# Corner summation of the deformable convolution: three fused multiply-add steps per item, two alternating PSUM accumulators, corner weights in SBUF, and a retimed index schedule

A Trainium2 kernel in raw Bass, reviewed for correctness before it was run.

## The reference

~~~python
import numpy as np
import jax
import jax.numpy as jnp
def _softmax(x, axis=-1):
    return jax.nn.softmax(x, axis=axis)
def _gelu(x):
    return jax.nn.gelu(x, approximate=True)
def _silu(x):
    return jax.nn.silu(x)
def _sigmoid(x):
    return jax.nn.sigmoid(x)
def _layernorm(x, axis=-1, eps=1e-05):
    m = jnp.mean(x, axis=axis, keepdims=True)
    v = jnp.var(x, axis=axis, keepdims=True)
    return (x - m) / jnp.sqrt(v + eps)
def _scatter_add(tgt, idx, src, axis=0):
    return tgt.at[idx].add(src)
def _segment_sum(src, seg, n):
    return jax.ops.segment_sum(src, seg, n)
kernel_name = 'mk_conv_preact_d2_conv_nchw256_r2_2fc7af'
def setup_inputs(seed: int=0):
    np.random.seed(seed)
    _w = jnp.asarray
    def _rec_inputs():
        import jax
        import jax.numpy as jnp
        _gk = jax.random.key(seed)
        x = 1.648e-05 + 1 * jax.random.normal(jax.random.fold_in(_gk, 1), (4, 128, 48, 48), jnp.float32)
        return x
    x = _rec_inputs()
    def _L0_conv_setup():
        import jax, jax.numpy as jnp
        import numpy as np
        from jax import lax
        B, CHI, CHO, H, W = (4, 128, 128, 48, 48)
        K = 9
        BN_EPS = 1e-05
        def _bilinear_gather(img, py, px):
            Hin, Win = (img.shape[1], img.shape[2])
            y0 = jnp.floor(py)
            x0 = jnp.floor(px)
            ly = py - y0
            lx = px - x0
            y0i = y0.astype(jnp.int32)
            x0i = x0.astype(jnp.int32)
            def corner(yi, xi, wgt):
                valid = (yi >= 0) & (yi < Hin) & (xi >= 0) & (xi < Win)
                yc = jnp.clip(yi, 0, Hin - 1)
                xc = jnp.clip(xi, 0, Win - 1)
                v = img[:, yc, xc]
                return v * (wgt * valid.astype(wgt.dtype))[None]
            return corner(y0i, x0i, (1 - ly) * (1 - lx)) + corner(y0i, x0i + 1, (1 - ly) * lx) + corner(y0i + 1, x0i, ly * (1 - lx)) + corner(y0i + 1, x0i + 1, ly * lx)
        def _forward(x, w_offset, b_offset, w_conv, b_conv, gamma, beta):
            om = lax.conv_general_dilated(x, w_offset, window_strides=(1, 1), padding=((1, 1), (1, 1)), dimension_numbers=('NCHW', 'OIHW', 'NCHW'))
            om = om + b_offset[None, :, None, None]
            dy = om[:, 0:2 * K:2]
            dx = om[:, 1:2 * K:2]
            mask = jax.nn.sigmoid(om[:, 2 * K:])
            ky, kx = jnp.meshgrid(jnp.arange(3), jnp.arange(3), indexing='ij')
            ky = ky.reshape(K).astype(x.dtype)
            kx = kx.reshape(K).astype(x.dtype)
            hh = jnp.arange(x.shape[2], dtype=x.dtype)
            ww = jnp.arange(x.shape[3], dtype=x.dtype)
            py = dy + (hh[None, :, None] + ky[:, None, None] - 1.0)[None]
            px = dx + (ww[None, None, :] + kx[:, None, None] - 1.0)[None]
            cols = jax.vmap(_bilinear_gather)(x, py, px)
            cols = cols * mask[:, None]
            wk = w_conv.reshape(w_conv.shape[0], w_conv.shape[1], K)
            out = jnp.einsum('bckhw,ock->bohw', cols, wk) + b_conv[None, :, None, None]
            mu = out.mean(axis=(0, 2, 3))
            var = out.var(axis=(0, 2, 3))
            xh = (out - mu[None, :, None, None]) * lax.rsqrt(var + BN_EPS)[None, :, None, None]
            y = gamma[None, :, None, None] * xh + beta[None, :, None, None]
            return jax.nn.relu(y)
        key = jax.random.key(seed)
        k1, k2, k3 = jax.random.split(key, 3)
        x = jax.random.normal(k1, (B, CHI, H, W), dtype=jnp.float32)
        w_offset = jax.random.normal(k2, (3 * K, CHI, 3, 3), dtype=jnp.float32) * 0.01
        b_offset = jnp.zeros((3 * K,), dtype=jnp.float32)
        fan_in = CHI * K
        w_conv = jax.random.normal(k3, (CHO, CHI, 3, 3), dtype=jnp.float32) / np.sqrt(fan_in)
        b_conv = jnp.zeros((CHO,), dtype=jnp.float32)
        gamma = jnp.ones((CHO,), dtype=jnp.float32)
        beta = jnp.zeros((CHO,), dtype=jnp.float32)
        return {'x': x, 'w_offset': w_offset, 'b_offset': b_offset, 'w_conv': w_conv, 'b_conv': b_conv, 'gamma': gamma, 'beta': beta}
    _L0_conv_all = _L0_conv_setup()
    _L0_conv_in = {k: v for k, v in _L0_conv_all.items() if k in ('w_offset', 'b_offset', 'w_conv', 'b_conv', 'gamma', 'beta')}
    del _L0_conv_all
    def _L1_conv_setup():
        import jax, jax.numpy as jnp
        import numpy as np
        STRIDE = (1, 1)
        PADDING = ((1, 1), (1, 1))
        DILATION = (1, 1)
        GROUPS = 1
        key = jax.random.key(seed)
        k1, k2, k3 = jax.random.split(key, 3)
        N, C_in, H, W = (32, 128, 32, 32)
        C_out, kH, kW = (128, 3, 3)
        x = jax.random.normal(k1, (N, C_in, H, W), dtype=jnp.float32)
        fan_in = C_in * kH * kW
        weight = jax.random.normal(k2, (C_out, C_in, kH, kW), dtype=jnp.float32) / np.sqrt(fan_in)
        bias = jax.random.normal(k3, (C_out,), dtype=jnp.float32) * 0.01
        return {'x': x, 'weight': weight, 'bias': bias}
    _L1_conv_all = _L1_conv_setup()
    _L1_conv_in = {k: v for k, v in _L1_conv_all.items() if k in ('weight', 'bias')}
    del _L1_conv_all
    return {'x': x, 'L0_conv_w_offset': _L0_conv_in['w_offset'], 'L0_conv_b_offset': _L0_conv_in['b_offset'], 'L0_conv_w_conv': _L0_conv_in['w_conv'], 'L0_conv_b_conv': _L0_conv_in['b_conv'], 'L0_conv_gamma': _L0_conv_in['gamma'], 'L0_conv_beta': _L0_conv_in['beta'], 'L1_conv_weight': _L1_conv_in['weight'], 'L1_conv_bias': _L1_conv_in['bias']}
def reference(x, L0_conv_w_offset, L0_conv_b_offset, L0_conv_w_conv, L0_conv_b_conv, L0_conv_gamma, L0_conv_beta, L1_conv_weight, L1_conv_bias):
    import jax
    import jax.numpy as jnp
    def _L0_conv_ref(x, w_offset, b_offset, w_conv, b_conv, gamma, beta):
        import jax, jax.numpy as jnp
        import numpy as np
        from jax import lax
        B, CHI, CHO, H, W = (4, 128, 128, 48, 48)
        K = 9
        BN_EPS = 1e-05
        def _bilinear_gather(img, py, px):
            Hin, Win = (img.shape[1], img.shape[2])
            y0 = jnp.floor(py)
            x0 = jnp.floor(px)
            ly = py - y0
            lx = px - x0
            y0i = y0.astype(jnp.int32)
            x0i = x0.astype(jnp.int32)
            def corner(yi, xi, wgt):
                valid = (yi >= 0) & (yi < Hin) & (xi >= 0) & (xi < Win)
                yc = jnp.clip(yi, 0, Hin - 1)
                xc = jnp.clip(xi, 0, Win - 1)
                v = img[:, yc, xc]
                return v * (wgt * valid.astype(wgt.dtype))[None]
            return corner(y0i, x0i, (1 - ly) * (1 - lx)) + corner(y0i, x0i + 1, (1 - ly) * lx) + corner(y0i + 1, x0i, ly * (1 - lx)) + corner(y0i + 1, x0i + 1, ly * lx)
        def _forward(x, w_offset, b_offset, w_conv, b_conv, gamma, beta):
            om = lax.conv_general_dilated(x, w_offset, window_strides=(1, 1), padding=((1, 1), (1, 1)), dimension_numbers=('NCHW', 'OIHW', 'NCHW'))
            om = om + b_offset[None, :, None, None]
            dy = om[:, 0:2 * K:2]
            dx = om[:, 1:2 * K:2]
            mask = jax.nn.sigmoid(om[:, 2 * K:])
            ky, kx = jnp.meshgrid(jnp.arange(3), jnp.arange(3), indexing='ij')
            ky = ky.reshape(K).astype(x.dtype)
            kx = kx.reshape(K).astype(x.dtype)
            hh = jnp.arange(x.shape[2], dtype=x.dtype)
            ww = jnp.arange(x.shape[3], dtype=x.dtype)
            py = dy + (hh[None, :, None] + ky[:, None, None] - 1.0)[None]
            px = dx + (ww[None, None, :] + kx[:, None, None] - 1.0)[None]
            cols = jax.vmap(_bilinear_gather)(x, py, px)
            cols = cols * mask[:, None]
            wk = w_conv.reshape(w_conv.shape[0], w_conv.shape[1], K)
            out = jnp.einsum('bckhw,ock->bohw', cols, wk) + b_conv[None, :, None, None]
            mu = out.mean(axis=(0, 2, 3))
            var = out.var(axis=(0, 2, 3))
            xh = (out - mu[None, :, None, None]) * lax.rsqrt(var + BN_EPS)[None, :, None, None]
            y = gamma[None, :, None, None] * xh + beta[None, :, None, None]
            return jax.nn.relu(y)
        return _forward(x, w_offset, b_offset, w_conv, b_conv, gamma, beta)
    def _L1_conv_ref(x, weight, bias):
        import jax, jax.numpy as jnp
        import numpy as np
        STRIDE = (1, 1)
        PADDING = ((1, 1), (1, 1))
        DILATION = (1, 1)
        GROUPS = 1
        y = jax.lax.conv_general_dilated(x, weight, window_strides=STRIDE, padding=PADDING, rhs_dilation=DILATION, dimension_numbers=('NCHW', 'OIHW', 'NCHW'), feature_group_count=GROUPS)
        return y + bias[None, :, None, None]
    def _gn(v, G=32, eps=1e-05):
        B_, C_, H_, W_ = v.shape
        g = v.reshape(B_, G, C_ // G, H_, W_)
        m = jnp.mean(g, axis=(2, 3, 4), keepdims=True)
        s = jnp.var(g, axis=(2, 3, 4), keepdims=True)
        return ((g - m) / jnp.sqrt(s + eps)).reshape(v.shape)
    def _ln_c(v, eps=1e-06):
        m = jnp.mean(v, axis=1, keepdims=True)
        s = jnp.var(v, axis=1, keepdims=True)
        return (v - m) / jnp.sqrt(s + eps)
    def _ln_t(v, eps=1e-05):
        m = jnp.mean(v, axis=-1, keepdims=True)
        s = jnp.var(v, axis=-1, keepdims=True)
        return (v - m) / jnp.sqrt(s + eps)
    def _to_tokens(v):
        B_, C_, H_, W_ = v.shape
        return v.reshape(B_, C_, H_ * W_).transpose(0, 2, 1)
    def _from_tokens(t, like):
        B_, C_, H_, W_ = like.shape
        return t.transpose(0, 2, 1).reshape(B_, C_, H_, W_)
    x = x + _L0_conv_ref(_gn(x), L0_conv_w_offset, L0_conv_b_offset, L0_conv_w_conv, L0_conv_b_conv, L0_conv_gamma, L0_conv_beta)
    x = x + _L1_conv_ref(_gn(x), L1_conv_weight, L1_conv_bias)
    return x
_drawn_inputs = setup_inputs
def setup_inputs(seed=0):
    import zlib
    import numpy as np
    out = dict(_drawn_inputs(seed))
    spreads = {'L0_conv_b_offset': (0.0, 0.1),
     'L0_conv_b_conv': (0.0, 0.8),
     'L0_conv_gamma': (1.0, 0.2),
     'L0_conv_beta': (0.0, 0.1)}
    factors = {'L1_conv_bias': 8.0}
    for name, (base, spread) in spreads.items():
        noise = np.random.default_rng([zlib.crc32(name.encode()), seed]).standard_normal(out[name].shape)
        drawn = base * np.exp(spread * noise) if base else spread * noise
        out[name] = jnp.asarray(drawn.astype(out[name].dtype))
    for name, factor in factors.items():
        out[name] = (out[name] * factor).astype(out[name].dtype)
    return out
~~~

## The kernel before

This version passed the check below.

Parts that the change does not touch are left out, as marked.

~~~python
import concourse.bass as bass
from concourse import mybir
from contextlib import ExitStack
F32 = mybir.dt.float32
I32 = mybir.dt.int32
ALU = mybir.AluOpType
ACT = mybir.ActivationFunctionType
P = 128
B, H, W = 4, 48, 48
HW = H * W
TAPS = 9
PW = W + 2
TILES = 3
CP = TILES * P
ROWS = CP // W
CHUNKS = HW // CP
ALL = B * CHUNKS
GROUP = 4
EPS = 1e-5
SIDE = H + 1
TABLE = SIDE * SIDE
ROUND = 12582912.0
NEWTON = 3
RSTEPS = 4 + 2 * NEWTON
STEPS = 6
BY_TILE = (0, ALL - 1)
TAP_SETS = ((0, 1, 2), (3, 4, 5), (6, 7, 8))
LAST_SETS = ((0, 1, 2), (3, 4, 5), (6, 7), (8,))
TILE_ROWS = 3
LEAD = 4
SUMS, TURNS = 5, 3
IMAGES = 2
def copy_lag(c):
    return 1 if c in BY_TILE else 2
def conv_lag(c):
    return 1 if c in BY_TILE else 2
SPREAD = {4: (0,), 5: (1,), 6: (2, 3), 7: (4, 5), 8: (6, 7)}
FIRST_SPREAD = {5: (0, 1), 6: (2, 3), 7: (4, 5), 8: (6, 7)}
LAST_TAPS = (8,)
def offset_taps(c, i):
    if c == 0 and i < 3:
        return 1, tuple(range(3 * i, 3 * i + 3))
    if i == 0 and c + 1 < ALL:
        return c + 1, LAST_TAPS
    spread = SPREAD if c else FIRST_SPREAD
    if c + 2 < ALL and i in spread:
        return c + 2, spread[i]
    return None, ()
SHIFT_SUMS = (2, 3, 4)
FIRST_TURN, FIRST_INDEX, FIRST_V_TURN, FIRST_V_COPY = 3, 4, 7, 8
OM_TURN, MASKS, OUT_COPY, V_TURN, V_COPY = 1, 3, 5, 6, 7
INDEX_SLOTS = {(2, 1): 1, (2, 2): 2, (2, 3): 3, (3, 0): 4, (3, 1): 5, (3, 2): 6, (3, 3): 7}
IDX_SLOT, WT_SLOT = (3, 0), (3, 3)
def items(c):
    if c not in BY_TILE:
        return [[(k, t) for t in range(TILES)] for k in range(TAPS)]
    return [[(k, t) for k in taps] for t in range(TILES) for taps in (LAST_SETS if (c, t) == (ALL - 1, TILES - 1) else TAP_SETS)]
def first_item(c):
    return sum(len(items(i)) for i in range(c))
def all_items():
    return [(c, i) for c in range(ALL) for i in range(len(items(c)))]
LAST_SUMS = len(all_items()) - 3
def last_use(c, unit):
    return next(i for i, units in enumerate(items(c)) if unit in units)
def item(c, i):
    return first_item(c) + i
def sums_at(c, i, slot=3):
    return 4 * item(c, i) + slot + 1
def turns_at(c, i):
    return item(c, i) + 1
def copies_at(c, i):
    return item(c, i) - copy_lag(c) + 1
def ready_sums(c):
    return sums_at(c - 1, *WT_SLOT)
def pos_step(part):
    return part * STEPS + 1
def landed(c, i):
    return 16 * sum(len(items(e)[i]) for e in range(c + 1) if i < len(items(e)))
TILE_ENDS = [(t + 1) * len(TAP_SETS) - 1 for t in range(TILES - 1)] + [len(items(ALL - 1)) - 1]
WARM_ITEMS = (4, 5, 6)
BANDS = 4
BR = H // BANDS
BP = BR * W
HB = BP // 2
HALF = W // 2
INV_EXTRA = (1, 3)
XN_PARTS = 3
X0 = tuple(range(CHUNKS + 1))
BAND_ORDER = (1, 0, 3, 2)
MIX = 4
def build(nc, x_d, tab_d, woff_d, wconv_d, w1_d, boff_d, par_d, grid_d, out_d):
    with ExitStack() as ctx:
        def sb(name, shape, dt=F32):
            return ctx.enter_context(nc.sbuf_tensor(name, shape, dt))
        def ps(name):
            return ctx.enter_context(nc.psum_tensor(name, [P, 512], F32))
        def sem(name):
            return ctx.enter_context(nc.semaphore(name))
# ... lines 99 to 102 left out
        mixed = g[:].rearrange("p k t q c -> p (k t q c)")[:, 0:MIX * PW * HALF].rearrange("p (m r w) -> p m r w", m=MIX, w=HALF)
        acc = sb("acc", [P, SUMS, TILES, P])
        cols = sb("cols", [P, TURNS, CP])
        woff = sb("woff", [P, TAPS, 27])
        wconv = sb("wconv", [P, TAPS, P])
# ... lines 108 to 116 left out
        gavg = sb("gavg", [P, P])
        om = sb("om", [27, CP])
        mask = sb("mask", [P, TILES, 9])
        pos = sb("pos", [P, TILES, 18])
        low = sb("low", [P, TILES, 18])
        less_frac = sb("less_frac", [P, TILES, 18])
        share = sb("share", [P, 2, 2, TILES, 9])
        edge = sb("edge", [P, TILES, 18])
        inside = sb("inside", [P, TILES, 18])
        vm = sb("vm", [P, TILES, 9])
        vsum = sb("vsum", [P, TILES, 9])
        vt = sb("vt", [9, CP])
        ut = sb("ut", [9, 2, P])
        my = sb("my", [P, 2, TILES, 9])
        row = sb("row", [P, TILES, 9])
        idx = sb("idx", [P, 2, TILES, 9], I32)
        wt0 = sb("wt0", [P, 2, TILES, 9])
        bst = sb("bst", [P, 2 * BANDS, 6])
        mv = sb("mv", [P, 2])
        dev = sb("dev", [P, 2])
        gscale = sb("gscale", [P, 2 * B])
        gshift = sb("gshift", [P, 2 * B, 17])
        ost = sb("ost", [P, ALL, 6])
        last_stats = sb("last_stats", [P, 15])
        omv = sb("omv", [P, 2])
        wz = sb("wz", [P, TILES, 9])
        rq = sb("rq", [P, 4])
        eps = sb("eps", [P, 1])
        std = sb("std", [P, 2 * B + 1])
        bna = sb("bna", [P, 4])
        OMT = ps("OMT")
        VU = ps("VU")
        TP = (ps("TP0"), ps("TP1"))
        CO = (ps("CO0"), ps("CO1"))
        PA = (ps("PA0"), ps("PA1"))
        first = PA[0][:, 0:CP].rearrange("p (u c) -> p u c", c=P)
        wt = PA[1][:, 0:2 * 4 * TILES * 9].rearrange("p (n q t k) -> p n q t k", n=2, q=4, k=9)
        OM, OT = OMT[0:27, 0:CP], OMT[:, CP:CP + 96]
        VT, UT = VU[0:9, 0:CP], VU[0:9, CP:CP + P]
        MX = ((OMT, VU, *TP), (*CO, *PA))
        x0_in = [sem(f"x0{i}_in") for i in range(CHUNKS)]
        xr_in = [sem(f"x{b}_in") for b in range(1, B)]
        wo_in = sem("wo_in")
        gr_in = sem("gr_in")
        wc_in = sem("wc_in")
        w1_in = sem("w1_in")
        consts = sem("consts")
        stats_in = sem("stats_in")
        dev_ready = sem("dev_ready")
        group_sums = sem("group_sums")
        gn_ready = sem("gn_ready")
        group_terms = sem("group_terms")
# ... lines 169 to 181 left out
        gathered = [sem(f"gathered{i}") for i in range(max(len(items(c)) for c in range(ALL)))]
        scaled = sem("scaled")
        sum_step = sem("sum_step")
        turned = sem("turned")
        copied = sem("copied")
# ... lines 187 to 230 left out
        def _(sp):
            for i in range(0, CHUNKS, 2):
                sp.dma_start(x[:, X0[i] * CP:X0[i + 1] * CP], x_d[:, 0, X0[i] * CP:X0[i + 1] * CP]).then_inc(x0_in[i], 16)
            sp.dma_start(woff[:], woff_d).then_inc(wo_in, 16)
            sp.dma_start(boff[:], boff_d).then_inc(wo_in, 16)
# ... lines 236 to 248 left out
        def _(pl):
            xn4 = xn[:].rearrange("p (b r) w -> p b r w", b=IMAGES)
            pl.memset(wz[:], 0.0).then_inc(consts, 1)
            pl.memset(eps[:], EPS).then_inc(consts, 1)
            pl.memset(last_stats[:, 0:1], float(B * HW - 2 * P)).then_inc(consts, 1)
            pl.memset(gshift[:], 0.0).then_inc(consts, 1)
            pl.memset(gavg[:], 1.0 / GROUP).then_inc(consts, 1)
            pl.memset(ident[:], 0.0).then_inc(consts, 1)
            gv = gavg[:].rearrange("p (a b) -> p a b", b=GROUP)
            pl.wait_ge(consts, 5)
            pl.affine_select(out=gv, in_=gv, compare_op=ALU.is_ge, fill=0.0, base=0,
                             pattern=[[-GROUP, P // GROUP], [0, GROUP]], channel_multiplier=1).then_inc(consts, 1)
            pl.wait_ge(consts, 7)
            pl.affine_select(out=gv, in_=gv, compare_op=ALU.is_ge, fill=0.0, base=GROUP - 1,
                             pattern=[[GROUP, P // GROUP], [0, GROUP]], channel_multiplier=-1).then_inc(consts, 1)
            pl.affine_select(out=ident[:], in_=ident[:], compare_op=ALU.not_equal, fill=1.0, base=0,
                             pattern=[[-1, P]], channel_multiplier=1).then_inc(consts, 1)
            pl.memset(xn4[:, :, 0:PW:PW - 1, :], 0.0).then_inc(consts, 1)
            pl.memset(xn4[:, :, 1:1 + H, 0:PW:PW - 1], 0.0).then_inc(consts, 1)
            for c in range(ALL):
                if c < 2:
                    pl.wait_ge(idx_ready, 2 * c + 1)
                else:
                    pl.wait_ge(sum_step, sums_at(c - 1, *IDX_SLOT))
                for i, units in enumerate(items(c)):
                    if c == 0 and i == len(TAP_SETS):
                        pl.wait_ge(idx_ready, 2)
                    if c:
                        used = max(last_use(c - 1, unit) for unit in units)
                        if i < len(items(c - 1)):
                            used = max(used, i)
                        if first_item(c - 1) + used > first_item(c) + i - LEAD:
                            pl.wait_ge(sum_step, (first_item(c - 1) + used + 1) * 4)
                    if first_item(c) + i >= LEAD:
                        pl.wait_ge(turned, first_item(c) + i - LEAD + 1)
                    for k, t in units:
                        pl.indirect_dma_start(
                            out=g[:, k, t].rearrange("p q c -> p (q c)"), out_offset=None, in_=tab_d,
                            in_offset=bass.IndirectOffsetOnAxis(ap=idx[:, c % 2, t, k:k + 1], axis=0),
                        ).then_inc(gathered[i], 16)
            def add(b):
                for j in range(0, BANDS, 2):
                    pl.wait_ge(relued, b * BANDS + (BAND_ORDER.index(j) + 1))
                    add_band(pl, b, j).then_inc(added, 1)
            def mix_band(b, h):
                pl.wait_ge(normed, b * BANDS + (h + 1))
                if b:
                    pl.wait_ge(conv1, MIX * ((b - 1) * BANDS + min(h + 2, BANDS)))
                for m in range(MIX):
                    mix(pl, b, h, m).then_inc(mixed_ready, 1)
            add(0)
            for b in range(B - 1):
# ... lines 301 to 308 left out
        def _(pe):
# ... lines 310 to 315 left out
            def shift_sums(b, taps=range(TAPS)):
# ... lines 317 to 320 left out
                if taps[-1] == TAPS - 1:
                    last.then_inc(u_summed, 1)
            def warm_up(n, bank=PA[0]):
                for _ in range(n):
                    nc.tensor.matmul(bank[:, 0:P], gavg[:], gavg[:], start=True, stop=True)
            def offset_conv(c, taps=range(TAPS), first=0, rows=ROWS):
                row = c // CHUNKS % IMAGES * PW + c % CHUNKS * ROWS + first
                for k in taps:
# ... lines 329 to 331 left out
                if taps[-1] == TAPS - 1 and c < 2:
                    last.then_inc(om_ready, 1)
            def turn_offsets(tiles=range(TILES)):
                for t in tiles:
# ... lines 336 to 340 left out
            def turn_v(c):
                if c < 2:
                    pe.wait_ge(v_ready, c + 1)
                else:
                    pe.wait_ge(sum_step, sums_at(c - 1, V_TURN, 0))
                for t in range(TILES):
                    last = nc.tensor.transpose(VT[:, t * P:(t + 1) * P], vsum[:, t, :], ident[:])
                if c == 0:
                    last.then_inc(v_turned, 1)
            def conv_shift(c, t, lo, hi):
                if c == ALL - 1 and t == 2:
                    pe.wait_ge(out_copied, 1)
                elif c == ALL - 1 and t == 1:
                    pe.wait_ge(copied, copies_at(c, 1))
                elif c > 1:
                    pe.wait_ge(copied, copies_at(c - 1, OUT_COPY))
                pe.wait_ge(u_copied, c // CHUNKS + 1)
                if c < 2:
                    pe.wait_ge(v_copied, c + 1)
                else:
                    pe.wait_ge(copied, copies_at(c - 1, V_COPY))
                nc.tensor.matmul(co_bank(c, t)[:, lo:hi], ut[:, c // CHUNKS % 2, :], vt[:, lo:hi], start=True, stop=False)
            def conv_item(c, i):
                units = items(c)[i]
                s = first_item(c) + i
                runs = [(k, t, P) for k, t in units] if c in BY_TILE else [(units[0][0], 0, CP)]
                if i == 0:
                    pe.wait_ge(wcs_ready, c // CHUNKS + 1)
                for n, (k, t, size) in enumerate(runs):
                    if k == 0:
                        conv_shift(c, t, t * P, t * P + size)
                    if n == 0:
                        pe.wait_ge(copied, s + 1)
                    last = nc.tensor.matmul(co_bank(c, t)[:, t * P:t * P + size], wcs[:, c // CHUNKS % 2, k, :], cols[:, s % TURNS, n * P:n * P + size],
                                            start=False, stop=(k == TAPS - 1))
                if c == ALL - 1 and i in TILE_ENDS:
                    last.then_inc(conved, 1)
            def turn_item(c, i):
                units = items(c)[i]
                s = first_item(c) + i
                pe.wait_ge(sum_step, (s + 1) * 4)
                if c in BY_TILE and s > 1:
                    pe.wait_ge(copied, s - 1)
                for n in range(len(units)):
                    last = nc.tensor.transpose(TP[s % 2][:, n * P:(n + 1) * P], acc[:, s % SUMS, n, :], ident[:])
                last.then_inc(turned, 1)
            pe.wait_ge(consts, 8)
            warm_up(14)
            group_mean(0)
            warm_up(2)
            group_var(0)
            warm_up(7)
            pe.wait_ge(wo_in, 32)
            pe.wait_ge(xn_ready, 1)
            offset_conv(0, first=0, rows=TILE_ROWS)
            pe.wait_ge(consts, 9)
            turn_first_offsets(0, (0,))
            pe.wait_ge(mask_ready, 1)
            pe.wait_ge(xn_ready, 2)
            offset_conv(0, first=TILE_ROWS, rows=ROWS - TILE_ROWS)
            turn_first_offsets(1, (1, 2))
            pe.wait_ge(wc_in, 32)
# ... lines 403 to 453 left out
            def layer1_band(n, h, stats=None):
                if n > 1:
                    pe.wait_ge(finished, 2 * (n - 1))
                for m in range(MIX):
# ... lines 458 to 461 left out
                    for ky in range(3):
                        w = (w1_rows[:, ky, 0], w_plus[:, ky], w_minus[:, ky], w1_rows[:, ky, 2])[m]
                        r = h * BR + ky
                        last = nc.tensor.matmul(MX[h % 2][m][:, 0:HB], w, mixed[:, m, r:r + BR, :], start=(ky == 0), stop=(ky == 2))
                    last.then_inc(conv1, 1)
                    if stats is not None and m == 0:
                        group_mean(stats)
# ... lines 469 to 478 left out
        def _(act):
            def norm_xn(b, part):
                first, last = (((0, TILE_ROWS + 1), (TILE_ROWS + 1, ROWS + 1), (ROWS + 1, H)) if b == 0 else ((0, ROWS + 1), (ROWS + 1, H)))[part]
                act.wait_ge(gn_ready, b + 1)
                nc.scalar.activation(interior(xn, b % IMAGES * PW + 1 + first, last - first), rows_of(x, b * HW + first * W, (last - first) * W),
                                     ACT.Identity, scale=scale_of(b), bias=shift_of(b)).then_inc(xn_ready, 1)
            def scale_weights(b):
                act.wait_ge(gn_ready, b + 1)
# ... lines 487 to 489 left out
                nc.scalar.activation(wcs[:, b % 2].rearrange("p k c -> p (k c)"), wconv[:].rearrange("p k c -> p (k c)"),
                                     ACT.Copy, scale=scale_of(b)).then_inc(wcs_ready, 1)
            def copy_u(b):
                act.wait_ge(u_summed, b + 1)
                nc.scalar.activation(ut[:, b % 2, :], UT, ACT.Copy).then_inc(u_copied, 1)
            def copy_offsets(lo=0, hi=CP):
                return nc.scalar.activation(om[:, lo:hi], OM[:, lo:hi], ACT.Identity, bias=boff[:])
            def masks(lo=0, hi=TILES):
                return nc.scalar.activation(mask[:, lo:hi], OT.rearrange("p (t n) -> p t n", n=32)[:, lo:hi, 18:27], ACT.Sigmoid)
            def copy_first_offsets(part, lo=0, hi=CP):
                act.wait_ge(om_ready, part + 1)
                copy_offsets(lo, hi).then_inc(om_copied, 1)
# ... lines 502 to 508 left out
            def copy_v(c):
                if c == 0:
                    act.wait_ge(v_turned, 1)
                else:
                    act.wait_ge(turned, turns_at(c - 1, FIRST_V_TURN if c == 1 else V_TURN))
                last = nc.scalar.activation(vt[:], VT, ACT.Copy)
                if c < 2:
                    last.then_inc(v_copied, 1)
            def copy_cols(c, i):
                size = len(items(c)[i]) * P
                s = first_item(c) + i
                act.wait_ge(turned, s + 1)
                nc.scalar.activation(cols[:, s % TURNS, 0:size], TP[s % 2][:, 0:size], ACT.Copy).then_inc(copied, 1)
            def copy_out_tile(t):
                lo, hi = t * P, (t + 1) * P
                act.wait_ge(conved, t + 1)
                nc.scalar.activation(o[:, (ALL - 1) * CP + lo:(ALL - 1) * CP + hi], co_bank(ALL - 1, t)[:, lo:hi],
                                     ACT.Identity, bias=params[:, 0:1]).then_inc(out_copied, 1)
            def copy_out(c):
                act.wait_ge(turned, turns_at(c + 1, conv_lag(c + 1) - 1))
                nc.scalar.activation(o[:, c * CP:(c + 1) * CP], CO[c % 2][:, 0:CP], ACT.Identity, bias=params[:, 0:1])
            def scale_item(c, i):
                act.wait_ge(gathered[i], landed(c, i))
                s = first_item(c) + i
                if 0 < s < LAST_SUMS:
                    act.wait_ge(sum_step, 4 * s)
                for n, (k, t) in enumerate(items(c)[i]):
                    last = nc.scalar.activation(first[:, n] if s < LAST_SUMS else g[:, k, t, 0, :], g[:, k, t, 0, :], ACT.Copy, scale=wt0[:, c % 2, t, k:k + 1])
                last.then_inc(scaled, 1)
            for i in range(1, CHUNKS, 2):
                act.dma_start(x[:, X0[i] * CP:X0[i + 1] * CP], x_d[:, 0, X0[i] * CP:X0[i + 1] * CP]).then_inc(x0_in[i], 16)
            act.wait_ge(consts, 2)
            nc.scalar.activation(mask[:, 0, 0:1], wz[:, 0, 0:1], ACT.Sqrt, bias=eps[:])
            deviation_of(0)
            act.wait_ge(consts, 11)
            norm_xn(0, 0)
            nc.scalar.activation(mask[:, 2], wz[:, 2], ACT.Sigmoid).then_inc(warm, 1)
            norm_xn(0, 1)
            act.wait_ge(wo_in, 32)
            copy_first_offsets(0, 0, TILE_ROWS * W)
            first_masks(0, 0, 1)
            norm_xn(0, 2)
            copy_first_offsets(1, TILE_ROWS * W, CP)
            first_masks(1, 1, TILES)
            copy_u(0)
# ... lines 554 to 559 left out
            for c in range(ALL):
# ... lines 561 to 563 left out
                if c < 2:
                    act.wait_ge(wt_ready, c + 2)
                else:
                    act.wait_ge(sum_step, ready_sums(c))
                for k in range(1 if c == 0 else 0, len(items(c))):
                    scale_item(c, k)
                    if c and ahead and k == OM_TURN:
                        act.wait_ge(turned, turns_at(c, 0))
                        copy_offsets()
                    if c and ahead and k == MASKS:
                        act.wait_ge(turned, turns_at(c, OM_TURN))
                        act.wait_ge(sum_step, sums_at(c, 2, 1))
                        masks()
                    if c and k == (1 if c in BY_TILE else OUT_COPY):
# ... lines 578 to 604 left out
            def relu(b):
                for j in BAND_ORDER:
                    ob = o[:, b * HW + j * BP:b * HW + (j + 1) * BP]
                    nc.scalar.activation(ob, ob, ACT.Relu, scale=bna[:, 0:1], bias=bna[:, 1:2]).then_inc(relued, 1)
            def normalise(b):
                act.wait_ge(gn_ready, b + B + 1)
                for h in range(BANDS):
# ... lines 612 to 617 left out
                    nc.scalar.activation(interior(xn, b % IMAGES * PW + first + 1, last - first), rows_of(x, b * HW + first * W, (last - first) * W),
                                         ACT.Identity, scale=scale_of(b + B), bias=shift_of(b + B)).then_inc(normed, 1)
            act.wait_ge(bn_terms, 7)
            nc.scalar.activation(std[:, 2 * B:], omv[:, 1:2], ACT.Sqrt, bias=eps[:]).then_inc(std_ready, 1)
# ... lines 622 to 627 left out
        def _(dve):
            def rsqrt(n, out, var):
                done = [0]
                def step(ins):
                    done[0] += 1
                    ins.then_inc(rsqrt_step, 1)
# ... lines 634 to 647 left out
            def deviation(n):
                dve.wait_ge(group_sums, 2 * n + 1)
                dve.wait_ge(group_terms, 2 * n + 1)
                nc.vector.tensor_tensor(dev[:, 0:1], mv[:, 0:1], group_stats(n)[:, 0:1], ALU.subtract).then_inc(dev_ready, 1)
                dve.wait_ge(dev_ready, n + 1)
                nc.vector.scalar_tensor_tensor(dev[:, 1:2], dev[:, 0:1], dev[:, 0:1], mv[:, 1:2], ALU.mult, ALU.add).then_inc(group_terms, 1)
# ... lines 654 to 666 left out
            def statistics(b):
                for j in range(CHUNKS):
                    if b == 0 and j in X0:
                        dve.wait_ge(x0_in[X0.index(j)], 16)
                    nc.vector.bn_stats(bst[:, j, :], x[:, b * HW + j * CP:b * HW + (j + 1) * CP]).then_inc(stats_in, 1)
                stats_done[0] += CHUNKS
                aggregate(CHUNKS)
            def indices(c, part, lo=0, hi=TILES):
# ... lines 675 to 681 left out
                nc.vector.scalar_tensor_tensor(low[:, n], ot[:, n, 0:18], -0.5, grid[:, j, n], ALU.add, ALU.add)
                nc.vector.scalar_tensor_tensor(pos[:, n], grid[:, j, n], -ROUND, ot[:, n, 0:18], ALU.add, ALU.add).then_inc(index_step, 1)
                dve.wait_ge(index_step, s + 1)
                nc.vector.tensor_scalar(low[:, n], low[:, n], ROUND - 1.0, ROUND + H - 1.0, ALU.max, ALU.min)
                nc.vector.tensor_scalar(pos[:, n], pos[:, n], -1.0, float(H), ALU.max, ALU.min).then_inc(index_step, 1)
                dve.wait_ge(index_step, s + 2)
                nc.vector.tensor_scalar(row[:, n], low[:, n, 0:9], -ROUND, float(SIDE), ALU.add, ALU.mult).then_inc(index_step, 1)
                if whole:
                    nc.vector.tensor_scalar(edge[:], pos[:], -1.0, float(H), ALU.mult, ALU.add)
                dve.wait_ge(index_step, s + 3)
                nc.vector.scalar_tensor_tensor(idx[:, c % 2, n], low[:, n, 9:18], float(b * TABLE + SIDE + 1) - ROUND, row[:, n], ALU.add, ALU.add).then_inc(idx_ready, 1)
                nc.vector.scalar_tensor_tensor(less_frac[:, n], low[:, n], -ROUND, pos[:, n], ALU.add, ALU.subtract).then_inc(index_step, 1)
                dve.wait_ge(index_step, s + 4)
                nc.vector.tensor_scalar(share[:, 0, :, n], by_axis, 1.0, None, ALU.add)
                last = nc.vector.tensor_scalar(share[:, 1, :, n], by_axis, -1.0, None, ALU.mult)
                if whole:
                    last = nc.vector.scalar_tensor_tensor(inside[:], pos[:], 1.0, edge[:], ALU.add, ALU.min)
                last.then_inc(index_step, 1)
                dve.wait_ge(mask_ready, part + 1)
                dve.wait_ge(index_step, s + 5)
                last = nc.vector.tensor_tensor(my[:, :, n], share[:, :, 0, n], mask[:, n].unsqueeze(1).to_broadcast([P, 2, hi - lo, 9]), ALU.mult)
                if whole:
                    last = nc.vector.scalar_tensor_tensor(vm[:], inside[:, :, 0:9], 1.0, mask[:], ALU.min, ALU.mult)
                last.then_inc(index_step, 1)
                dve.wait_ge(index_step, s + 6)
                flat = "p a t k -> p a (t k)"
                size = (hi - lo) * 9
                nc.vector.tensor_tensor(wt[:, c % 2, :, n].rearrange("p (a b) t k -> p a b (t k)", b=2),
                                        my[:, :, n].rearrange(flat).unsqueeze(2).to_broadcast([P, 2, 2, size]),
                                        share[:, :, 1, n].rearrange(flat).unsqueeze(1).to_broadcast([P, 2, 2, size]), ALU.mult)
                last = nc.vector.tensor_tensor(wt0[:, c % 2, n], my[:, 0, n], share[:, 0, 1, n], ALU.mult)
                last.then_inc(wt_ready, 1)
                if whole:
                    if c:
                        dve.wait_ge(v_turned, c)
                    nc.vector.scalar_tensor_tensor(vsum[:], inside[:, :, 9:18], 1.0, vm[:], ALU.min, ALU.mult).then_inc(v_ready, 1)
            def later_indices(c, step):
                b, j = divmod(c, CHUNKS)
                ot = OT.rearrange("p (t n) -> p t n", n=32)
                by_axis = less_frac[:].rearrange("p t (x k) -> p x t k", x=2)
                flat = "p a t k -> p a (t k)"
                size = TILES * 9
                if step == 1:
                    dve.wait_ge(turned, turns_at(c - 1, OM_TURN))
                    nc.vector.scalar_tensor_tensor(low[:], ot[:, :, 0:18], -0.5, grid[:, j], ALU.add, ALU.add)
                    nc.vector.scalar_tensor_tensor(pos[:], grid[:, j], -ROUND, ot[:, :, 0:18], ALU.add, ALU.add)
                elif step == 2:
                    nc.vector.tensor_scalar(low[:], low[:], ROUND - 1.0, ROUND + H - 1.0, ALU.max, ALU.min)
                    nc.vector.tensor_scalar(pos[:], pos[:], -1.0, float(H), ALU.max, ALU.min)
                elif step == 3:
                    nc.vector.tensor_scalar(row[:], low[:, :, 0:9], -ROUND, float(SIDE), ALU.add, ALU.mult)
                    nc.vector.tensor_scalar(edge[:], pos[:], -1.0, float(H), ALU.mult, ALU.add)
                elif step == 4:
                    dve.wait_ge(sum_step, sums_at(c - 1, 2, 3))
                    nc.vector.scalar_tensor_tensor(idx[:, c % 2], low[:, :, 9:18], float(b * TABLE + SIDE + 1) - ROUND, row[:], ALU.add, ALU.add)
                    nc.vector.scalar_tensor_tensor(less_frac[:], low[:], -ROUND, pos[:], ALU.add, ALU.subtract)
                elif step == 5:
                    nc.vector.tensor_scalar(share[:, 0], by_axis, 1.0, None, ALU.add)
                    nc.vector.tensor_scalar(share[:, 1], by_axis, -1.0, None, ALU.mult)
                    nc.vector.scalar_tensor_tensor(inside[:], pos[:], 1.0, edge[:], ALU.add, ALU.min)
                elif step == 6:
                    dve.wait_ge(copied, copies_at(c - 1, MASKS))
                    nc.vector.tensor_tensor(my[:], share[:, :, 0], mask[:].unsqueeze(1).to_broadcast([P, 2, TILES, 9]), ALU.mult)
                    nc.vector.scalar_tensor_tensor(vm[:], inside[:, :, 0:9], 1.0, mask[:], ALU.min, ALU.mult)
                else:
                    dve.wait_ge(turned, turns_at(c - 2, FIRST_V_TURN if c == 2 else V_TURN))
                    nc.vector.tensor_tensor(wt[:, c % 2].rearrange("p (a b) t k -> p a b (t k)", b=2),
                                            my[:].rearrange(flat).unsqueeze(2).to_broadcast([P, 2, 2, size]),
                                            share[:, :, 1].rearrange(flat).unsqueeze(1).to_broadcast([P, 2, 2, size]), ALU.mult)
                    nc.vector.tensor_tensor(wt0[:, c % 2], my[:, 0], share[:, 0, 1], ALU.mult)
                    nc.vector.scalar_tensor_tensor(vsum[:], inside[:, :, 9:18], 1.0, vm[:], ALU.min, ALU.mult)
            def tile_statistics(t):
                dve.wait_ge(out_copied, t + 1)
                out = last_stats[:, 3 + 6 * (t - 1):9 + 6 * (t - 1)] if t else ost[:, ALL - 1, :]
                lo = (ALL - 1) * CP + t * P
                nc.vector.bn_stats(out, o[:, lo:lo + P]).then_inc(bn_terms, 1)
            def out_statistics(c):
                dve.wait_ge(copied, copies_at(c + 1, 1 if c + 1 in BY_TILE else OUT_COPY))
                nc.vector.bn_stats(ost[:, c, :], o[:, c * CP:(c + 1) * CP])
            def sum_item(c, i):
                units = items(c)[i]
                s = first_item(c) + i
                (k, t), size = units[0], len(units)
                if size > 1 and units[1][0] == k:
                    corners, weights = g[:, k, t:t + size], wt[:, c % 2, :, t:t + size, k].rearrange("p q u -> p u q")
                else:
                    corners, weights = g[:, k:k + size, t], wt[:, c % 2, :, t, k:k + size].rearrange("p q u -> p u q")
                def prepare(slot):
                    if c and c + 1 < ALL and (i, slot) in INDEX_SLOTS:
                        later_indices(c + 1, INDEX_SLOTS[i, slot])
                if i == 0 and c < 2:
                    dve.wait_ge(wt_ready, c + 2)
                elif i == 0:
                    dve.wait_ge(sum_step, ready_sums(c))
                prepare(0)
                dve.wait_ge(gathered[i], landed(c, i))
                nc.vector.tensor_tensor(corners[:, :, 1:4, :], corners[:, :, 1:4, :],
                                        weights[:, :, 1:4].unsqueeze(3).to_broadcast([P, size, 3, P]), ALU.mult).then_inc(sum_step, 1)
                dve.wait_ge(scaled, s + 1)
                dve.wait_ge(sum_step, 4 * s + 1)
                some = first[:, 0:size]
                if s >= LAST_SUMS:
                    nc.vector.tensor_tensor(corners[:, :, 0:2, :], corners[:, :, 0:2, :], corners[:, :, 2:4, :], ALU.add).then_inc(sum_step, 2)
                    dve.wait_ge(sum_step, 4 * s + 3)
                    nc.vector.tensor_tensor(acc[:, s % SUMS, 0:size, :], corners[:, :, 0, :], corners[:, :, 1, :], ALU.add).then_inc(sum_step, 1)
                    return
                prepare(1)
                nc.vector.tensor_tensor(some, corners[:, :, 1, :], some, ALU.add).then_inc(sum_step, 1)
                dve.wait_ge(sum_step, 4 * s + 2)
                prepare(2)
                nc.vector.tensor_tensor(some, corners[:, :, 2, :], some, ALU.add).then_inc(sum_step, 1)
                dve.wait_ge(sum_step, 4 * s + 3)
                prepare(3)
                nc.vector.tensor_tensor(acc[:, s % SUMS, 0:size, :], corners[:, :, 3, :], some, ALU.add).then_inc(sum_step, 1)
            statistics(0)
            deviation(0)
            y, t, nv = (rq[:, i:i + 1] for i in range(1, 4))
            dve.wait_ge(group_sums, 2)
            dve.wait_ge(std_ready, 1)
            nc.vector.tensor_scalar(nv, group_stats(0)[:, 1:2], EPS, -0.5, ALU.add, ALU.mult).then_inc(inv_ready, 1)
            inverse_std(0, y)
            nc.vector.tensor_scalar(t, y, y, nv, ALU.mult, ALU.mult).then_inc(inv_ready, 1)
            dve.wait_ge(inv_ready, 3)
            nc.vector.scalar_tensor_tensor(scale_of(0), t, 1.5, y, ALU.add, ALU.mult).then_inc(inv_ready, 1)
            dve.wait_ge(inv_ready, 4)
            nc.vector.scalar_tensor_tensor(shift_of(0), group_stats(0)[:, 0:1], -1.0, scale_of(0), ALU.mult, ALU.mult).then_inc(gn_ready, 1)
            dve.wait_ge(gr_in, 16)
            dve.wait_ge(warm, 1)
            indices(0, 0, 0, 1)
            indices(0, 1, 1, TILES)
            for c in range(ALL):
                b, j = c // CHUNKS + 1, c % CHUNKS
                prep = b < B
                for k in range(len(items(c))):
                    sum_item(c, k)
                    if c and k == (2 if c in BY_TILE else 7):
                        out_statistics(c - 1)
                    if c == ALL - 1 and k == 4:
# ... lines 820 to 870 left out
            def finish(n, h):
# ... lines 872 to 881 left out
                dve.wait_ge(unmixed, s + 2)
                nc.vector.tensor_tensor(odd, odd, m2, ALU.subtract).then_inc(unmixed, 1)
                dve.wait_ge(unmixed, s + 3)
                nc.vector.tensor_tensor(even, even, m2, ALU.add).then_inc(finished, 1)
                dve.wait_ge(conv1, MIX * n + 4)
                dve.wait_ge(unmixed, s + 4)
                nc.vector.tensor_tensor(odd, odd, m3, ALU.subtract).then_inc(finished, 1)
            sums(0)
            deviation(B)
# ... lines 891 to 904 left out
def kernel(x, L0_conv_w_offset, L0_conv_b_offset, L0_conv_w_conv, L0_conv_b_conv, L0_conv_gamma, L0_conv_beta,
# ... lines 906 to 931 left out
    aps = [nc.dram_tensor(name, a.shape, F32, kind="ExternalInput").ap() for name, a in arrays.items()]
    out = nc.dram_tensor("out_dram", (P, B * HW), F32, kind="ExternalOutput").ap()
# ... lines 934 to 938 left out
~~~

## The change

The rewrite replaces the wide product and three adds per gathered item with three rounds of `scalar_tensor_tensor`. Each round multiplies one corner by its [P, 1] weight and adds the running sum. ScalarE's scaled first corner alternates between the banks PA0 and PA1, so it can be prepared one item ahead of VectorE. The weights `wt` move from PA1 to SBUF to free that bank. The index pipeline for the next chunk is packed into six steps that fit the three slots of an item.

~~~diff
--- before.py
+++ after.py
@@ -28,8 +28,9 @@
 LAST_SETS = ((0, 1, 2), (3, 4, 5), (6, 7), (8,))
 TILE_ROWS = 3
 LEAD = 4
 SUMS, TURNS = 5, 3
+SUM_STEPS = 3
 IMAGES = 2
 def copy_lag(c):
     return 1 if c in BY_TILE else 2
 def conv_lag(c):
@@ -48,10 +49,10 @@
     return None, ()
 SHIFT_SUMS = (2, 3, 4)
 FIRST_TURN, FIRST_INDEX, FIRST_V_TURN, FIRST_V_COPY = 3, 4, 7, 8
 OM_TURN, MASKS, OUT_COPY, V_TURN, V_COPY = 1, 3, 5, 6, 7
-INDEX_SLOTS = {(2, 1): 1, (2, 2): 2, (2, 3): 3, (3, 0): 4, (3, 1): 5, (3, 2): 6, (3, 3): 7}
-IDX_SLOT, WT_SLOT = (3, 0), (3, 3)
+INDEX_SLOTS = {(2, 1): 1, (2, 2): 2, (3, 0): 3, (3, 1): 4, (3, 2): 5, (4, 0): 6}
+IDX_SLOT, WT_SLOT = (3, 1), (4, 0)
 def items(c):
     if c not in BY_TILE:
         return [[(k, t) for t in range(TILES)] for k in range(TAPS)]
     return [[(k, t) for k in taps] for t in range(TILES) for taps in (LAST_SETS if (c, t) == (ALL - 1, TILES - 1) else TAP_SETS)]
@@ -63,10 +64,10 @@
 def last_use(c, unit):
     return next(i for i, units in enumerate(items(c)) if unit in units)
 def item(c, i):
     return first_item(c) + i
-def sums_at(c, i, slot=3):
-    return 4 * item(c, i) + slot + 1
+def sums_at(c, i, slot=SUM_STEPS - 1):
+    return SUM_STEPS * item(c, i) + slot + 1
 def turns_at(c, i):
     return item(c, i) + 1
 def copies_at(c, i):
     return item(c, i) - copy_lag(c) + 1
@@ -129,8 +130,9 @@
         ut = sb("ut", [9, 2, P])
         my = sb("my", [P, 2, TILES, 9])
         row = sb("row", [P, TILES, 9])
         idx = sb("idx", [P, 2, TILES, 9], I32)
+        wt = sb("wt", [P, 2, 4, TILES, 9])
         wt0 = sb("wt0", [P, 2, TILES, 9])
         bst = sb("bst", [P, 2 * BANDS, 6])
         mv = sb("mv", [P, 2])
         dev = sb("dev", [P, 2])
@@ -148,10 +150,9 @@
         VU = ps("VU")
         TP = (ps("TP0"), ps("TP1"))
         CO = (ps("CO0"), ps("CO1"))
         PA = (ps("PA0"), ps("PA1"))
-        first = PA[0][:, 0:CP].rearrange("p (u c) -> p u c", c=P)
-        wt = PA[1][:, 0:2 * 4 * TILES * 9].rearrange("p (n q t k) -> p n q t k", n=2, q=4, k=9)
+        FIRST = [bank[:, 0:CP].rearrange("p (u c) -> p u c", c=P) for bank in PA]
         OM, OT = OMT[0:27, 0:CP], OMT[:, CP:CP + 96]
         VT, UT = VU[0:9, 0:CP], VU[0:9, CP:CP + P]
         MX = ((OMT, VU, *TP), (*CO, *PA))
         x0_in = [sem(f"x0{i}_in") for i in range(CHUNKS)]
@@ -277,9 +278,9 @@
                         used = max(last_use(c - 1, unit) for unit in units)
                         if i < len(items(c - 1)):
                             used = max(used, i)
                         if first_item(c - 1) + used > first_item(c) + i - LEAD:
-                            pl.wait_ge(sum_step, (first_item(c - 1) + used + 1) * 4)
+                            pl.wait_ge(sum_step, (first_item(c - 1) + used + 1) * SUM_STEPS)
                     if first_item(c) + i >= LEAD:
                         pl.wait_ge(turned, first_item(c) + i - LEAD + 1)
                     for k, t in units:
                         pl.indirect_dma_start(
@@ -377,9 +378,9 @@
                     last.then_inc(conved, 1)
             def turn_item(c, i):
                 units = items(c)[i]
                 s = first_item(c) + i
-                pe.wait_ge(sum_step, (s + 1) * 4)
+                pe.wait_ge(sum_step, (s + 1) * SUM_STEPS)
                 if c in BY_TILE and s > 1:
                     pe.wait_ge(copied, s - 1)
                 for n in range(len(units)):
                     last = nc.tensor.transpose(TP[s % 2][:, n * P:(n + 1) * P], acc[:, s % SUMS, n, :], ident[:])
@@ -529,12 +530,12 @@
                 nc.scalar.activation(o[:, c * CP:(c + 1) * CP], CO[c % 2][:, 0:CP], ACT.Identity, bias=params[:, 0:1])
             def scale_item(c, i):
                 act.wait_ge(gathered[i], landed(c, i))
                 s = first_item(c) + i
-                if 0 < s < LAST_SUMS:
-                    act.wait_ge(sum_step, 4 * s)
+                if 1 < s < LAST_SUMS:
+                    act.wait_ge(sum_step, SUM_STEPS * (s - 1))
                 for n, (k, t) in enumerate(items(c)[i]):
-                    last = nc.scalar.activation(first[:, n] if s < LAST_SUMS else g[:, k, t, 0, :], g[:, k, t, 0, :], ACT.Copy, scale=wt0[:, c % 2, t, k:k + 1])
+                    last = nc.scalar.activation(FIRST[s % 2][:, n] if s < LAST_SUMS else g[:, k, t, 0, :], g[:, k, t, 0, :], ACT.Copy, scale=wt0[:, c % 2, t, k:k + 1])
                 last.then_inc(scaled, 1)
             for i in range(1, CHUNKS, 2):
                 act.dma_start(x[:, X0[i] * CP:X0[i + 1] * CP], x_d[:, 0, X0[i] * CP:X0[i + 1] * CP]).then_inc(x0_in[i], 16)
             act.wait_ge(consts, 2)
@@ -728,23 +729,23 @@
                 elif step == 2:
                     nc.vector.tensor_scalar(low[:], low[:], ROUND - 1.0, ROUND + H - 1.0, ALU.max, ALU.min)
                     nc.vector.tensor_scalar(pos[:], pos[:], -1.0, float(H), ALU.max, ALU.min)
                 elif step == 3:
+                    dve.wait_ge(sum_step, sums_at(c - 1, 2, 2))
                     nc.vector.tensor_scalar(row[:], low[:, :, 0:9], -ROUND, float(SIDE), ALU.add, ALU.mult)
                     nc.vector.tensor_scalar(edge[:], pos[:], -1.0, float(H), ALU.mult, ALU.add)
+                    nc.vector.scalar_tensor_tensor(less_frac[:], low[:], -ROUND, pos[:], ALU.add, ALU.subtract)
                 elif step == 4:
-                    dve.wait_ge(sum_step, sums_at(c - 1, 2, 3))
                     nc.vector.scalar_tensor_tensor(idx[:, c % 2], low[:, :, 9:18], float(b * TABLE + SIDE + 1) - ROUND, row[:], ALU.add, ALU.add)
-                    nc.vector.scalar_tensor_tensor(less_frac[:], low[:], -ROUND, pos[:], ALU.add, ALU.subtract)
-                elif step == 5:
                     nc.vector.tensor_scalar(share[:, 0], by_axis, 1.0, None, ALU.add)
                     nc.vector.tensor_scalar(share[:, 1], by_axis, -1.0, None, ALU.mult)
                     nc.vector.scalar_tensor_tensor(inside[:], pos[:], 1.0, edge[:], ALU.add, ALU.min)
-                elif step == 6:
+                elif step == 5:
                     dve.wait_ge(copied, copies_at(c - 1, MASKS))
                     nc.vector.tensor_tensor(my[:], share[:, :, 0], mask[:].unsqueeze(1).to_broadcast([P, 2, TILES, 9]), ALU.mult)
                     nc.vector.scalar_tensor_tensor(vm[:], inside[:, :, 0:9], 1.0, mask[:], ALU.min, ALU.mult)
                 else:
+                    dve.wait_ge(sum_step, sums_at(c - 1, 3, 2))
                     dve.wait_ge(turned, turns_at(c - 2, FIRST_V_TURN if c == 2 else V_TURN))
                     nc.vector.tensor_tensor(wt[:, c % 2].rearrange("p (a b) t k -> p a b (t k)", b=2),
                                             my[:].rearrange(flat).unsqueeze(2).to_broadcast([P, 2, 2, size]),
                                             share[:, :, 1].rearrange(flat).unsqueeze(1).to_broadcast([P, 2, 2, size]), ALU.mult)
@@ -772,28 +773,32 @@
                 if i == 0 and c < 2:
                     dve.wait_ge(wt_ready, c + 2)
                 elif i == 0:
                     dve.wait_ge(sum_step, ready_sums(c))
-                prepare(0)
                 dve.wait_ge(gathered[i], landed(c, i))
-                nc.vector.tensor_tensor(corners[:, :, 1:4, :], corners[:, :, 1:4, :],
-                                        weights[:, :, 1:4].unsqueeze(3).to_broadcast([P, size, 3, P]), ALU.mult).then_inc(sum_step, 1)
-                dve.wait_ge(scaled, s + 1)
-                dve.wait_ge(sum_step, 4 * s + 1)
-                some = first[:, 0:size]
                 if s >= LAST_SUMS:
-                    nc.vector.tensor_tensor(corners[:, :, 0:2, :], corners[:, :, 0:2, :], corners[:, :, 2:4, :], ALU.add).then_inc(sum_step, 2)
-                    dve.wait_ge(sum_step, 4 * s + 3)
+                    nc.vector.tensor_tensor(corners[:, :, 1:4, :], corners[:, :, 1:4, :],
+                                            weights[:, :, 1:4].unsqueeze(3).to_broadcast([P, size, 3, P]), ALU.mult).then_inc(sum_step, 1)
+                    dve.wait_ge(scaled, s + 1)
+                    dve.wait_ge(sum_step, SUM_STEPS * s + 1)
+                    nc.vector.tensor_tensor(corners[:, :, 0:2, :], corners[:, :, 0:2, :], corners[:, :, 2:4, :], ALU.add).then_inc(sum_step, 1)
+                    dve.wait_ge(sum_step, SUM_STEPS * s + 2)
                     nc.vector.tensor_tensor(acc[:, s % SUMS, 0:size, :], corners[:, :, 0, :], corners[:, :, 1, :], ALU.add).then_inc(sum_step, 1)
                     return
+                first = FIRST[s % 2]
+                def add_corner(q, out):
+                    for n, (k, t) in enumerate(units):
+                        last = nc.vector.scalar_tensor_tensor(out[:, n], g[:, k, t, q, :], wt[:, c % 2, q, t, k:k + 1], first[:, n], ALU.mult, ALU.add)
+                    last.then_inc(sum_step, 1)
+                dve.wait_ge(scaled, s + 1)
+                prepare(0)
+                add_corner(1, first)
+                dve.wait_ge(sum_step, SUM_STEPS * s + 1)
                 prepare(1)
-                nc.vector.tensor_tensor(some, corners[:, :, 1, :], some, ALU.add).then_inc(sum_step, 1)
-                dve.wait_ge(sum_step, 4 * s + 2)
+                add_corner(2, first)
+                dve.wait_ge(sum_step, SUM_STEPS * s + 2)
                 prepare(2)
-                nc.vector.tensor_tensor(some, corners[:, :, 2, :], some, ALU.add).then_inc(sum_step, 1)
-                dve.wait_ge(sum_step, 4 * s + 3)
-                prepare(3)
-                nc.vector.tensor_tensor(acc[:, s % SUMS, 0:size, :], corners[:, :, 3, :], some, ALU.add).then_inc(sum_step, 1)
+                add_corner(3, acc[:, s % SUMS])
             statistics(0)
             deviation(0)
             y, t, nv = (rq[:, i:i + 1] for i in range(1, 4))
             dve.wait_ge(group_sums, 2)
~~~

## The check

The check is the build for the chip, then a run in the instruction-level simulator with its race detector on. The run must end, and the outputs must be finite and agree with the reference within bounds. The ways it can end:

A. it passes
B. a data race: two accesses to the same memory (SBUF, PSUM or DRAM) that nothing orders, a PSUM bank conflict among them
C. a semaphore race: a wait that different increments can meet, or an increment or clear that is not ordered with a wait and can change what the wait sees
D. deadlock or hang: instructions wait on each other for ever, whether the build finds the cycle, the simulator stops, or the run times out
E. NaN or inf turns up in an output or on the way
F. wrong values: finite, but they differ from the reference by more than the check allows
G. a read of memory that was never written or still holds another tile's data, or an access out of bounds
H. the build refuses the kernel: no space, an operand or instruction that the hardware rules do not allow, or a check of the builder such as low-precision accumulation
I. the chip stops the program with an error

## The review, before the run

The riskiest place is the reuse of the accumulators `FIRST[s % 2]`. ScalarE writes the bank in `scale_item`, and VectorE reads and rewrites it in `add_corner`. ScalarE now waits for `SUM_STEPS * (s - 1)`, which means items 0 to s-2 are complete. Item s-2 is the last user of that parity. VectorE waits for `scaled, s + 1` before it touches the bank. While VectorE is in bank s%2, ScalarE can be writing only the other one, because item s+2 needs `3 * (s + 1)`. Items 0 and 1 need no wait, since each bank is fresh. PE's early warm-up writes PA0, and they come before the first offset conversions, on which the first gather depends. This is safe in data and in bank.

Counts of `sum_step`:
- Normal items increment once per `add_corner`, three in all. The last three items (s = 214 to 216) increment 1+1+1; the old `2` is gone.
- There are 24·9+1 = 217 items, so the counter ends at 651.
- The waits in Pool and PE, and `sums_at`, all use `SUM_STEPS`. No visible literal 4 is left.

Index steps for the next chunk, with s the item's number:
- Step 1 at (2,1) comes before the increment to 3s+2. `masks()` waits `sums_at(c, 2, 1)` = 3s+2, so the VectorE and ScalarE reads of the OMT bank stay apart.
- Step 2 at (2,2) follows the wait for 3s+2, which covers step 1.
- Step 3 at (3,0) has no wait from its own item, since `scaled` covers only up to item s-2. The added `sums_at(c - 1, 2, 2)` closes that.
- Step 4 at (3,1) follows 3s+1, so `row`, `edge` and `less_frac` have landed. None of its four instructions depends on another. `IDX_SLOT` (3,1) gives 3s+2, the increment after the `idx` write.
- Step 5 at (3,2) follows 3s+2 and keeps the wait on `copied` for the mask.
- Step 6 at (4,0) waits `sums_at(c - 1, 3, 2)`, which covers `my` and `vm`. `WT_SLOT` (4,0) gives 3s+1, the increment just after it. `turn_v` waits for item 6, which is later.

Reuse of `idx`, `wt` and `wt0`: slot (c+1)%2 was last used by chunk c-1. VectorE has already waited for that chunk's `gathered` and `scaled`, and on `sum_step` for its own sums, which read `wt`. Safe.

`acc` has five slots. The gather of item s waits for the transposes through s-4, so slot s-5 is free. `g` is overwritten only after the sums of its last user, now counted in threes. Both are safe.

Deadlock: ScalarE's only changed wait is looser. VectorE now waits for `scaled` before the first step, but `scale_item(c, k)` precedes every wait of its iteration and needs only item s-2. The mask wait at (3,2) needs ScalarE's iteration 3. That iteration needs sum (2,1) and the transpose of item 1, both already passed. No cycle.

Operand rules: in0 and the scalar are in SBUF and only `first` is in PSUM. This meets the one-PSUM-input rule of the Trainium skill, "PSUM — Partial Sum Buffer". All operands are fp32 and start at partition 0. `(g * wt) + first` is the right operand order. The in-place output has the same access pattern as in1.

Layout: the new `wt` has the same strides as the old PSUM view (108, 27, 9, 1), so every rearrange still holds. It costs 864 bytes per partition. A count of the declared and inferred tensors gives about 195 KB of the roughly 208 KiB available.

Numerics: corner 0 is scaled on ScalarE and corners 1 to 3 are added in the same order as before.

Least trust goes to left-out lines: `group_stats`, the later `warm_up` banks and any hidden user of PA1. During the corner sums PA1 was a VectorE-only bank and ScalarE now writes it. `layer1_band` calls `group_mean` right after m == 0, which points to statistics in OMT or CO0. A warm-up in PA1 would already have met VectorE's reads of `wt` in the passing version.

A 84%, B 7%, C 1%, D 3%, E 1%, F 2%, G 0.5%, H 1%, I 0.5%.

Forecast: A

## The result

The version passed the check. It also gave the right result on a Trainium2 chip.

## Why

**The accumulators in PA0 and PA1.** `scale_item` puts the scaled first corner of item s into `FIRST[s % 2]`, and VectorE adds corners into the same bank. ScalarE first runs `act.wait_ge(sum_step, SUM_STEPS * (s - 1))`. For s = 2 that is 3, so item 0, the last user of PA0, is finished. VectorE in turn runs `dve.wait_ge(scaled, s + 1)` before it touches the bank. Hence ScalarE can fill one bank while VectorE works in the other, and the two never share one. A wait one item shorter, `SUM_STEPS * (s - 2)`, would let ScalarE overwrite a live sum (not run).

Items 0 and 1 skip the wait because no earlier item used their banks. The printed warm-ups in PA0 come ahead of `offset_conv(0, ...)` in PE order, and the first gather depends on that convolution.

**The count of `sum_step`.** Each ordinary item calls `add_corner` three times, one increment each. The last three items increment 1 + 1 + 1, the old `then_inc(sum_step, 2)` having become 1. There are 217 items, so the count ends at 651. The printed `sum_step` waits on Pool, PE, ScalarE and VectorE now take `SUM_STEPS`, directly or through `sums_at`. A literal 4 left in `turn_item` would ask for 868 at the last item and never be met (not run).

**The sums within one item.** The second and third `add_corner` read what the one before wrote. `SUM_STEPS * s + 1` and `SUM_STEPS * s + 2` stand between them. Inside one `add_corner` the units write separate `out[:, n]`.

**The index steps.** With three slots an item, slot 0 has no wait of its own on `sum_step`: `scaled, s + 1` proves only that items up to s-2 are summed. Two steps fall there.
- Step 3, at (3, 0), reads `low` and `pos` from step 2 at (2, 2). `dve.wait_ge(sum_step, sums_at(c - 1, 2, 2))` orders them.
- Step 6, at (4, 0), reads `my` and `vm` from step 5 at (3, 2). `dve.wait_ge(sum_step, sums_at(c - 1, 3, 2))` orders them.

Without either line a VectorE read would follow a VectorE write with no semaphore between. The Trainium skill, "VectorE: DVE Perf Modes", reports stale reads when two such instructions are consecutive, and none with one operation between them. Here the three instructions of `add_corner(3, ...)` lie between, so what is certain is only that nothing would order the pair, which the check counts as a data race. Dropping the lines was not run.

The move of `less_frac` into step 3 matters as well. Step 4 now reads it through `by_axis`, and the wait for 3s + 1 at (3, 1) lies between.

**The published slots.** `idx` is written at (3, 1) and `IDX_SLOT` is `(3, 1)`. `wt` and `wt0` are written at (4, 0) and `WT_SLOT` is `(4, 0)`. In each case the increment counted is that of the `add_corner` right after the write. `masks()` waits for the second increment of item 2, which follows step 1's reads of the offset bank.

**Operands.** In `add_corner` only `first` is in PSUM; `g` and `wt` are in SBUF. Had `wt` stayed in PA1, it would have shared a bank with the odd accumulator.

**Not settled.** Lines left out hold the calls of `copy_cols`, and with them their order after `masks()`, and may hold further users of the PA banks besides the printed `warm_up` and `layer1_band`. The pass shows that they fit, not how. No timing is shown.

## On a chip

This version was also run on a Trainium2 chip and gave the right result, so its values are not left open. The check counts a PSUM bank conflict as a data race, and none was reported; the Trainium skill, "PSUM — Partial Sum Buffer", says that on silicon two engines meeting in one bank and quadrant raise an error and spoil data, and in this code the `scaled` and `sum_step` waits keep ScalarE and VectorE apart in the two accumulators. Nothing shown tells whether the change made the kernel faster.

## The review in hindsight

The forecast was right. The deciding steps were the parity argument for `FIRST[s % 2]`, where "Item s-2 is the last user of that parity", and the walk through the six index steps. That walk saw that slot 0 has no wait of its own on the previous item and that the two added waits supply it. It also matched `IDX_SLOT` and `WT_SLOT` with the increment after each write.

One sentence is too loose: "ScalarE's only changed wait is looser". Moving `WT_SLOT` from `(3, 3)` to `(4, 0)` also moves ScalarE's `ready_sums(c)` to a later step, and Pool's wait through `IDX_SLOT` goes from the first increment of item 3 to the second. A deadlock check has to include both.

They are harmless. Both wait at the start of chunk c for item 3 or 4 of chunk c-1. By then ScalarE has issued all its scaling for c-1 and Pool all its gathers for c-1, so VectorE can reach those items.

## What to carry to other kernels

When the number of semaphore steps per item changes, recount every increment and every wait, special paths such as the last items included, and look for the old number left as a literal. When a pipeline is packed into fewer slots, check for each step which wait covers the step before it; a step that reads an earlier step's result and is no longer covered by a wait or an explicit drain needs a new one, even on one engine. When a single buffer becomes two by parity, the writer must wait for the item two back, and every other engine that uses either PSUM bank in the same quadrant must be ordered with the accumulation.
